# A change to a kernel

A Trainium2 kernel in raw Bass. Each change is traced through the code before it is run; then its result is given, and at the end why.

## The inputs

From the reference program:

~~~python
kernel_name = 'mk_recurrent_d1_jaxref_r8_3ca12a'
~~~

The reference program's inputs, by name, type and shape:

~~~text
L0_attn_x: float32 [8, 512, 128]
L0_attn_ln1_w: float32 [128]
L0_attn_ln1_b: float32 [128]
L0_attn_in_proj_w: float32 [644, 128]
L0_attn_conv_w: float32 [384, 4]
L0_attn_conv_b: float32 [384]
L0_attn_dt_bias: float32 [4]
L0_attn_A_log: float32 [4]
L0_attn_D: float32 [4]
L0_attn_norm_w: float32 [256]
L0_attn_out_proj_w: float32 [128, 256]
L0_attn_ln2_w: float32 [128]
L0_attn_ln2_b: float32 [128]
L0_attn_mlp_w1: float32 [512, 128]
L0_attn_mlp_b1: float32 [512]
L0_attn_mlp_w2: float32 [128, 512]
L0_attn_mlp_b2: float32 [128]
L0_ffn_n1_w: float32 [128]
L0_ffn_n2_w: float32 [128]
L0_ffn_wq: float32 [128, 128]
L0_ffn_wk: float32 [128, 128]
L0_ffn_wv: float32 [128, 128]
L0_ffn_wo: float32 [128, 128]
L0_ffn_qn_w: float32 [8]
L0_ffn_kn_w: float32 [8]
L0_ffn_gate_w: float32 [4, 128]
L0_ffn_e0_up: float32 [256, 128]
L0_ffn_e0_down: float32 [128, 256]
L0_ffn_e1_w1: float32 [256, 128]
L0_ffn_e1_w2: float32 [256, 128]
L0_ffn_e1_down: float32 [128, 256]
L0_ffn_e2_l1: float32 [256, 128]
L0_ffn_e2_l2: float32 [256, 256]
L0_ffn_e2_l3: float32 [256, 256]
L0_ffn_e2_l4: float32 [128, 256]
L0_ffn_e3_down: float32 [128, 128]
L0_ffn_e3_up: float32 [256, 128]
L0_ffn_e3_out: float32 [128, 256]
~~~

## The kernel

This version passes the check below. Parts that the changes do not touch are left out, as marked.

~~~python
from contextlib import ExitStack
import concourse.bass as bass
from concourse import mybir
F32 = mybir.dt.float32
F32R = mybir.dt.float32r
BF16 = mybir.dt.bfloat16
ALU = mybir.AluOpType
ACT = mybir.ActivationFunctionType
AX = mybir.AxisListType
P = 128
B, L, D = 8, 512, 128
T = L // P
# ... lines 13 to 17 left out
G = 4
# ... lines 19 to 21 left out
EPS = 1e-5
EPS_RMS = 1.1920929e-07
# ... lines 24 to 33 stand in the diff
SIGMOID_AT = (8, 10, 13, 14, 15)
JOIN_AT = (16, 17, 19)
# ... lines 36 to 39 left out
for _name, _n in (("qkv", 3 * D), ("x", CONV), ("zdt", DI + NH), ("wo", OC), ("op", 2 * D),
                  ("gate", E), ("e0u", 256), ("e3a", 128), ("e2a", 256), ("w1", 512),
                  ("e3b", 256), ("e2b", 512), ("e2c", 512), ("e1a", 256), ("e1b", 256),
# ... lines 43 to 52 left out
def build(nc, x, weights, vectors, rows, consts, out):
    with ExitStack() as ctx:
        def sb(name, shape, dt=F32):
            return ctx.enter_context(nc.sbuf_tensor("sb_" + name, shape, dt))
        def ps(name, shape, dt=F32):
            return ctx.enter_context(nc.psum_tensor(name, shape, dt))
        per, lead, made = {}, {}, []
        def signal(name, per_round, ahead=0):
            sem = ctx.enter_context(nc.semaphore(name))
            per[sem.name], lead[sem.name] = per_round, ahead
            made.append(sem)
            return sem
        def at(sem, r, k):
            return (r + 2 + lead[sem.name]) * per[sem.name] + k
        W = sb("W", [P, W_TOTAL])
        vec = sb("vec", [P, V_TOTAL])
        row = sb("row", [P, R_TOTAL])
        cst = sb("cst", [P, 5 * P + 16])
        ident = cst[:, 0:P]
        upto = cst[:, P:2 * P]
        after = cst[:, 2 * P:3 * P]
        ones = cst[:, 3 * P:4 * P]
        future = cst[:, 4 * P:5 * P]
        before = cst[:, 5 * P:5 * P + 16].rearrange("p (e f) -> p e f", e=E)
        identb = sb("identb", [P, P], BF16)
        maskb = sb("maskb", [P, P], BF16)
# ... lines 79 to 101 left out
        tokqk = sb("tokqk", [P, T, 2, AH, 32])
        qT = sb("qT", [P, G, L], F32R)
# ... lines 104 to 111 stand in the diff
        ao = sb("ao", [P, T, D])
        aoT = sb("aoT", [P, L])
        xc = sb("xc", [P, 3, L + 3])
        cv = sb("cv", [P, 3, L])
        cm = sb("cm", [P, L])
        xact = sb("xact", [P, 3, L])
        cT = sb("cT", [NS, L])
# ... lines 119 to 159 left out
        h1 = sb("h1", [P, 2, L])
        h3a = sb("h3a", [P, L])
        h3b = sb("h3b", [P, 2, L])
        gs = sb("gs", [P, T, D])
# ... lines 164 to 171 stand in the diff
        wh_loaded = signal("wh_loaded", 0)
        wt_loaded = signal("wt_loaded", 0)
# ... lines 174 to 176 left out
        m_moved = [signal(f"m_moved{g}", 4 * 16) for g in range(G)]
# ... lines 178 to 181 left out
        pool_set = signal("pool_set", 0)
        dve_set = signal("dve_set", 0)
# ... lines 184 to 189 stand in the diff
        z_ps = signal("z_ps", T)
        op_ps = signal("op_ps", 1)
        ot_ps = signal("ot_ps", G - 1)
# ... lines 193 to 196 left out
        x1T_ps = signal("x1T_ps", 1)
        gate_ps = signal("gate_ps", 1)
# ... lines 199 to 209 stand in the diff
        y_ps = signal("y_ps", T)
        hn_ps = signal("hn_ps", T - 1)
# ... lines 212 to 228 left out
        xfT_sb = signal("xfT_sb", 1)
        x1T_sb = signal("x1T_sb", 1)
# ... lines 231 to 237 stand in the diff
        zs_sb = signal("zs_sb", 1)
        dec_sb = signal("dec_sb", 1)
        seg_sb = signal("seg_sb", T)
        p_sb = signal("p_sb", G * UNITS)
        oT_sb = signal("oT_sb", G)
# ... lines 243 to 265 left out
        mx_sb = signal("mx_sb", G * UNITS)
        mhl_sb = signal("mhl_sb", 2 * G)
# ... lines 268 to 286 left out
        pm_sb = signal("pm_sb", G * UNITS)
        xw_sb = signal("xw_sb", T - 1)
# ... lines 289 to 299 stand in the diff
                sp_e.sem_inc(sem, per[sem.name])
            sp_e.dma_start(xin[:], x[0].rearrange("(t p) c -> p t c", p=P)).then_inc(x_loaded, 16)
            sp_e.dma_start(cst[:], consts).then_inc(c_loaded, 16)
            sp_e.dma_start(vec[:], vectors).then_inc(c_loaded, 16)
            sp_e.dma_start(row[:], rows).then_inc(c_loaded, 16)
            sp_e.dma_start(W[:, 0:W_HEAD], weights[:, 0:W_HEAD]).then_inc(wh_loaded, 16)
# ... lines 306 to 316 stand in the diff
                    sp_e.wait_ge(out_stored, at(out_stored, r, 0))
# ... lines 318 to 334 stand in the diff
                        .then_inc(out_stored, 16)
            rnd(-1, False, True, 1)
            with sp_e.Fori(0, B - 2) as r:
# ... lines 338 to 340 left out
            for t in range(T):
                sp_e.wait_ge(last_join, 2 * t + 2)
                sp_e.dma_start(out[B - 1, t * P:(t + 1) * P, :], xres[:, t, :]).then_inc(last_stored, 16)
            sp_e.wait_ge(out_stored, at(out_stored, B - 1, 0))
            sp_e.wait_ge(last_stored, 16 * T)
        @block.tensor
        def _(pe):
            def mm(o, lhsT, rhs, start=True, stop=True):
                return pe.matmul(o, lhsT, rhs, start=start, stop=stop, skip_group_check=True)
# ... lines 350 to 353 left out
            def prep_a(r):
                pe.wait_ge(xab_sb, at(xab_sb, r, 1))
                pe.wait_ge(seg_sb, at(seg_sb, r, T))
# ... lines 357 to 360 left out
            def max_scores_of_four(r, g, part):
                if g == 0 and part == 0:
                    pe.wait_ge(qT_sb, at(qT_sb, r, G))
# ... lines 364 to 376 stand in the diff
                               qT[32 * j:32 * j + 32, g, i * P:(i + 1) * P],
# ... lines 378 to 459 stand in the diff
                for t in range(T):
                    i = pe.transpose(R[3][:, t * P:(t + 1) * P], oT[:, g % 2, t * P:(t + 1) * P], ident)
# ... lines 462 to 468 stand in the diff
                i.then_inc(cum_ps, 1)
            def segments(r, c):
                pe.wait_ge(rs_sb, at(rs_sb, r, c + 1))
                if c == 0:
                    pe.wait_ge(moe_sb, at(moe_sb, r, 4 * E))
                elif c == 1:
                    pe.wait_ge(h_sb, at(h_sb, r, 1))
                else:
                    pe.wait_ge(h_sb, at(h_sb, r, 2 * c - 1))
                mm(R[1][:, :], after, rs[:, c % 2].rearrange("p h t -> p (h t)")).then_inc(seg_ps, 1)
            def scan_inputs(r, c):
                s = slice(c * P, (c + 1) * P)
                pe.wait_ge(conv_sb, at(conv_sb, r, 1))
                pe.wait_ge(c_moved, at(c_moved, r, 16))
                if c == 0:
                    pe.wait_ge(moe_sb, at(moe_sb, r, E))
                else:
                    pe.wait_ge(yT_sb, at(yT_sb, r, c))
                for n in range(3):
                    pe.transpose(R[2][:, n * P:(n + 1) * P], xact[:, n, s], ident)
                mm(R[2][:, 3 * P:4 * P], xact[0:NS, 2, s], cT[:, s]).then_inc(xt_ps, 1)
            def scan_outputs(r, c):
# ... lines 491 to 495 left out
                else:
                    pe.wait_ge(h_sb, at(h_sb, r, 2 * c - 1))
                    pe.wait_ge(ao_sb, at(ao_sb, r, 2 * c))
                    mm(R[3][:, DI:2 * DI], cT[:, s], hst[:], True, False)
                for n in range(2):
                    mm(R[3][:, n * P:(n + 1) * P], xact[:, n, s], diag_d[:, n, :], c == 0 and n == 0, False)
                for h in range(NH):
                    i = mm(R[3][:, h * HP:(h + 1) * HP], wm[:, c % 2, h, :],
                           xdt[:, c % 2, h * HP:(h + 1) * HP], False, True)
                i.then_inc(y_ps, 1)
            def new_state(r, c):
# ... lines 507 to 514 stand in the diff
                pe.wait_ge(gm_sb, at(gm_sb, r, c + 1))
                for n in range(2):
                    i = pe.transpose(R[2][:, n * P:(n + 1) * P], yz[:, c % 2, n * P:(n + 1) * P], ident)
                i.then_inc(yT_ps, 1)
            def ring_free(r, k):
                if k == 0:
                    pe.wait_ge(xfT_sb, at(xfT_sb, r, 1))
                elif k == 1:
                    pe.wait_ge(x1T_sb, at(x1T_sb, r, 1))
                elif k == 2:
                    pe.wait_ge(gate_sb, at(gate_sb, r, 1))
                elif k == 3:
                    pe.wait_ge(x2_sb, at(x2_sb, r, 2))
                elif k - 4 <= 14:
                    pe.wait_ge(act_up, at(act_up, r, k - 3))
                elif k - 4 == 15:
                    pe.wait_ge(mT_sb, at(mT_sb, r, 1))
                elif k - 4 in (16, 17):
                    pe.wait_ge(act_up, at(act_up, r, k - 4))
                elif k - 4 in (18, 19):
                    pe.wait_ge(h1_sb, at(h1_sb, r, k - 21))
# ... lines 536 to 542 stand in the diff
                    pe.wait_ge(act_up, at(act_up, r, ins))
                if len(src) == 1:
                    lhs = [w(name)[:, n * P:(n + 1) * P]]
                else:
                    lhs = [w2(name, 256)[:, kk, n * P:(n + 1) * P] for kk in range(2)]
                for kk, (a, b) in enumerate(zip(lhs, src)):
# ... lines 549 to 558 stand in the diff
                for e, (h, name) in enumerate(((h0, "e0d"), (h1, "e1d"), (h2c, "e2d"), (h3b, "e3d"))):
                    for n in range(2):
                        i = mm(R[(22 + t) % 4][:, e * OC:(e + 1) * OC], h[:, n, t * P:(t + 1) * P],
                               w2(name, OC)[:, n, :], n == 0, n == 1)
                i.then_inc(moe_ps, 1)
            def project_x(r, n):
                pe.wait_ge(qkv_sb, at(qkv_sb, r, n + 1))
                mm(bank(n), w("x")[:, n * P:(n + 1) * P], xaT[:]).then_inc(xbc_ps, 1)
            def project_z(r, n):
# ... lines 568 to 572 left out
                mm(bank(t)[:, 0:DI + NH], xaT[:, t * P:(t + 1) * P], w("zdt")).then_inc(z_ps, 1)
            def stage_b(r, tail, head):
# ... lines 575 to 586 left out
                if head:
                    pe.wait_ge(xbT_sb, at(xbT_sb, r, 0))
                    pe.wait_ge(p_sb, at(p_sb, r, 0))
                    for t in range(T):
                        mm(bank(t)[:, 0:3 * D], xbT[:, t * P:(t + 1) * P], w("qkv")).then_inc(qkv_ps, 1)
# ... lines 592 to 637 left out
                def m_group(g, part):
                    if head:
                        max_scores_of_four(r, g, part)
                x_in = [xfT[:]]
# ... lines 642 to 652 left out
                if tail:
                    up(r, 8, "e3b", 1, [h3a[:]])
                    up(r, 9, "e2b", 0, [h2a[:, 0], h2a[:, 1]], 5)
                m_group(1, 0)
                if tail:
                    up(r, 10, "e2b", 1, [h2a[:, 0], h2a[:, 1]])
                    up(r, 11, "w1", 2, [x1T[:]])
                m_group(1, 1)
# ... lines 661 to 681 stand in the diff
                    for t in range(T):
                        for n in range(4):
                            i = mm(R[0][:, t * P:(t + 1) * P], hm[:, n, t * P:(t + 1) * P],
# ... lines 685 to 705 stand in the diff
            def stage_a(r):
                scan_inputs(r, 0)
                for e in range(G * UNITS):
                    g, u = e // UNITS, e % UNITS
# ... lines 710 to 751 stand in the diff
                pe.sem_inc(sem, per[sem.name])
# ... lines 753 to 768 left out
        def _(act):
            def evac_qkv(r):
                act.wait_ge(lo_sb, at(lo_sb, r, 0))
                act.wait_ge(pv_ps, at(pv_ps, r, 0))
                for t in range(T):
                    act.wait_ge(qkv_ps, at(qkv_ps, r, t + 1))
                    act.activation(qk[:, t].rearrange("p a h d -> p (a h d)"), bank(t)[:, 0:2 * D], ACT.Copy)
# ... lines 776 to 788 stand in the diff
                    act.wait_ge(ot3_ps, at(ot3_ps, r, 1))
                else:
                    act.wait_ge(ot_ps, at(ot_ps, r, g - 1 if g else 0))
                act.activation(oT[:, g % 2, :], R[0][:, :], ACT.Copy).then_inc(oT_sb, 1)
# ... lines 793 to 809 left out
            def hidden(r, k, dst, func, bias=0.0):
                act.wait_ge(up_ps, at(up_ps, r, k + 1 if k < 15 else k))
                act.activation(dst, R[k % 4][:, :], func, bias=bias).then_inc(act_up, 1)
            def inverse_root(r, src, steps, sig, scale, which):
# ... lines 814 to 816 left out
                act.activation(steps[:, 1, :], steps[:, 0, :], ACT.Exp, scale=-0.5).then_inc(sig, 1)
            def evac_xc(r, n):
                act.wait_ge(xbc_ps, at(xbc_ps, r, n + 1))
                act.activation(xc[:, n, 3:L + 3], bank(n), ACT.Copy).then_inc(xc_sb, 1)
            def evac_z(r, n):
                t = (3, 0, 1, 2)[n]
                act.wait_ge(z_ps, at(z_ps, r, n + 1))
                act.activation(zraw[:, t, :], bank(t)[:, 0:DI + NH], ACT.Copy).then_inc(z_sb, 1)
            def stage_b(r, tail, head):
# ... lines 826 to 831 left out
                if tail:
                    act.wait_ge(aoT_ps, at(aoT_ps, r, 1))
                    act.activation(aoT[:], R[0][:, :], ACT.Copy).then_inc(aoT_sb, 1)
# ... lines 835 to 853 left out
                if head:
# ... lines 855 to 860 left out
                    act.activation(rqk[:, 2], rqk[:, 1], ACT.Exp, scale=-0.5).then_inc(rqk_sb, 1)
# ... lines 862 to 872 left out
                if head:
# ... lines 874 to 883 left out
                    act.activation(sp[:, 2], sp[:, 1], ACT.Exp, scale=-1.0).then_inc(spe_sb, 1)
                if tail:
                    act.wait_ge(gate_sb, at(gate_sb, r, 6))
                    act.wait_ge(wts_sb, at(wts_sb, r, 0))
                    act.activation(gt[:, 5], gt[:, 4], ACT.Exp).then_inc(gexp_sb, 1)
                if head:
                    act.wait_ge(e_ps, at(e_ps, r, 0))
                    for g in range(G):
                        act.wait_ge(qkT_ps, at(qkT_ps, r, 2 * g + 1))
                        act.activation(qT[:, g, :], bank(2 * g % 4), ACT.Copy).then_inc(qT_sb, 1)
                if tail:
                    act.wait_ge(moe_ps, at(moe_ps, r, 0))
                    act.wait_ge(pv_ps, at(pv_ps, r, 0))
# ... lines 897 to 913 left out
                if head:
# ... lines 915 to 917 left out
                    act.wait_ge(y_ps, at(y_ps, r, 0))
                    act.wait_ge(c_moved, at(c_moved, r, 0))
                    act.activation(xact[:], cv[:], ACT.Silu).then_inc(conv_sb, 1)
                if tail:
                    act.wait_ge(h1_sb, at(h1_sb, r, 0))
                    act.wait_ge(y_ps, at(y_ps, r, 0))
                    hidden(r, 16, h1a[:, 0], ACT.Silu)
                    hidden(r, 17, h1a[:, 1], ACT.Silu)
                if head:
# ... lines 927 to 938 stand in the diff
                act.activation(gs[:], x2[:], ACT.Exp, scale=-1.0).then_inc(gs_sb, 1)
# ... lines 940 to 946 left out
            def stage_a(r, tail):
# ... lines 948 to 952 left out
                act.activation(dec[:].rearrange("p a c h -> p (a c h)"), S[0][:, 0, 0:48],
                               ACT.Exp).then_inc(dec_sb, 1)
                for e in range(G * UNITS):
# ... lines 956 to 961 left out
                    if u == (2 if g == 0 else 1):
                        act.wait_ge(seg_ps, at(seg_ps, r, g + 1))
                        act.wait_ge(wm_sb, at(wm_sb, r, g - 1))
                        act.activation(es[:, g % 2].rearrange("p h t -> p (h t)"), R[1][:, :],
# ... lines 966 to 973 stand in the diff
                        evac_a(r)
# ... lines 975 to 977 left out
                evac_values(r, G - 1)
            for sem in act_sems:
                act.sem_inc(sem, per[sem.name])
            for sem in (ry_sb, r2_sb, r3_sb, aoT_sb, x2ss_sb, xfT_sb, x1T_sb, gexp_sb, act_up, gs_sb):
                act.sem_inc(sem, per[sem.name])
# ... lines 983 to 985 left out
            act.activation(neg_a[:], row[:, R_ALOG:R_ALOG + NH], ACT.Exp).then_inc(act_set, 1)
# ... lines 987 to 999 left out
        def _(dve):
# ... lines 1001 to 1003 left out
            def values(r, g, turned, done):
# ... lines 1005 to 1009 left out
                tt(ao[:, :, 32 * g:32 * g + 32].rearrange("p t (j d) -> p t j d", j=4),
                   view[:, :, :, 0:HD], rden[:].unsqueeze(3).broadcast_to([P, T, 4, HD]),
# ... lines 1012 to 1035 stand in the diff
                    dve.wait_ge(conv_act, at(conv_act, r, n + 1))
                else:
                    dve.wait_ge(conv_dve, at(conv_dve, r, (TAPS - 1) * n + 2 - k))
                stt(out=cv[:, n], in0=xc[:, n, k:k + L], scalar=vcol(V_CONVW + TAPS * n + k), in1=cv[:, n],
                    op0=ALU.mult, op1=ALU.add).then_inc(conv_dve, 1)
            def stats(r):
# ... lines 1042 to 1046 left out
                dve.sem_inc(dve_passed, 1)
# ... lines 1048 to 1060 left out
            def gate_logits(r):
                flat = [gt[:, n].rearrange("p t e -> p (t e)") for n in range(12)]
                dve.wait_ge(gate_ps, at(gate_ps, r, 1))
                dve.tensor_copy(flat[0], R[2][:, 0:T * E]).then_inc(gate_sb, 1)
                yield
                dve.wait_ge(gate_sb, at(gate_sb, r, 1))
                tt(flat[1], flat[0], flat[0], ALU.is_equal).then_inc(gate_sb, 1)
                yield
                ts(flat[2], flat[0], FMAX, -FMAX, ALU.min, ALU.max).then_inc(gate_sb, 1)
                yield
                dve.wait_ge(gate_sb, at(gate_sb, r, 3))
                tt(flat[3], flat[2], flat[1], ALU.mult).then_inc(gate_sb, 1)
                yield
                dve.wait_ge(gate_sb, at(gate_sb, r, 4))
                dve.tensor_reduce(g1[:, 0, :], gt[:, 3], AX.X, ALU.max).then_inc(gate_sb, 1)
# ... lines 1076 to 1080 left out
            def gate_weights(r):
                prob = gt[:, 6]
                dve.wait_ge(gexp_sb, at(gexp_sb, r, 1))
                dve.tensor_reduce(g1[:, 1, :], gt[:, 5], AX.X, ALU.add).then_inc(wts_sb, 1)
# ... lines 1085 to 1107 left out
                dve.tensor_reduce(gt[:, 7], gq[:, 0], AX.X, ALU.add).then_inc(wts_sb, 1)
# ... lines 1109 to 1163 left out
            def stage_b(r, tail, head):
# ... lines 1165 to 1173 left out
                if tail:
# ... lines 1175 to 1179 left out
                    dve.sem_inc(dve_passed, 1)
# ... lines 1181 to 1204 left out
                if head:
# ... lines 1206 to 1211 left out
                    flat = sq[:].rearrange("p t a h d -> p t (a h d)")
                    tt(flat, flat, wqk[:].rearrange("p a h d -> p (a h d)").unsqueeze(1)
                       .broadcast_to([P, T, 2 * D]), ALU.mult).then_inc(nqk_sb, 1)
# ... lines 1215 to 1218 left out
                for a in range(2):
                    if head:
                        parts = tokqk[:, :, a, :, 0:2 * HD * (1 + a)]
                        dve.tensor_copy(
                            parts.rearrange("p t h (n d) -> p t h n d", d=HD)[:, :, :, ::1 + a].bitcast(F32R),
                            sq[:, :, a].unsqueeze(3).broadcast_to([P, T, AH, 2, HD])).then_inc(nqk_sb, 1)
# ... lines 1225 to 1243 left out
                if head:
                    dve.wait_ge(e_ps, at(e_ps, r, 0))
                    for g in range(G):
                        dve.wait_ge(qkT_ps, at(qkT_ps, r, 2 * g + 2))
                        dve.tensor_copy(kT[:, g, :], bank((2 * g + 1) % 4)).then_inc(kT_sb, 1)
                    dve.wait_ge(xc_sb, at(xc_sb, r, 3))
# ... lines 1250 to 1256 stand in the diff
                        if m >= WEIGHTS_FROM:
                            next(weights, None)
# ... lines 1259 to 1271 left out
                if tail:
                    for n in range(2):
                        dve.wait_ge(up_ps, at(up_ps, r, 18 + n))
                        dve.wait_ge(act_up, at(act_up, r, 16 + n))
# ... lines 1276 to 1313 left out
            def scan_products(r, c):
                dve.wait_ge(xt_ps, at(xt_ps, r, c + 1))
                dve.wait_ge(y_ps, at(y_ps, r, c - 1))
                dve.wait_ge(xw_sb, at(xw_sb, r, c - 1 if c >= 2 else 0))
                dve.wait_ge(hn_ps, at(hn_ps, r, c - 1 if c >= 2 else 0))
                tt(xdt[:, c % 2, :].rearrange("p (h d) -> p h d", h=NH),
                   R[2][:, 0:DI].rearrange("p (h d) -> p h d", h=NH),
                   dt[:, c, :].unsqueeze(2).broadcast_to([P, NH, HP]), ALU.mult).then_inc(xdt_sb, 1)
                dve.tensor_copy(btok[:, c % 2, :], R[2][:, DI:DI + NS])
                tt(gm[:, c % 2, :], R[2][:, 3 * P:4 * P], upto, ALU.mult).then_inc(gm_sb, 1)
            def scan_weights(r, c):
                dve.wait_ge(seg_sb, at(seg_sb, r, c + 1))
                dve.wait_ge(gm_sb, at(gm_sb, r, c + 1))
                dve.wait_ge(y_ps, at(y_ps, r, c - 1))
                tt(wm[:, c % 2], es[:, c % 2], gm[:, c % 2, :].unsqueeze(1).broadcast_to([P, NH, P]),
                   ALU.mult).then_inc(wm_sb, 1)
            def scan_combine(r, c):
                dve.wait_ge(y_ps, at(y_ps, r, c + 1))
# ... lines 1332 to 1398 left out
            for n in range(2):
                ts(diag_d[:, n, :], ident, vcol(V_DCH + n), None, ALU.mult).then_inc(dve_set, 1)
# ... lines 1401 to 1418 left out
        def _(pool):
            tt, ts = pool.tensor_tensor, pool.tensor_scalar
            def first_norms(r, step):
                var = mv[:, :, 1]
                if step == 0:
# ... lines 1424 to 1426 left out
                    pool.sem_inc(pool_passed, 1)
# ... lines 1428 to 1430 left out
                elif step == 1:
# ... lines 1432 to 1436 left out
                    pool.sem_inc(pool_passed, 1)
# ... lines 1438 to 1447 left out
            def stage_b(r, tail, head):
# ... lines 1449 to 1452 left out
                if head:
                    pool.wait_ge(xc_sb, at(xc_sb, r, 3))
                    pool.wait_ge(conv_sb, at(conv_sb, r, 0))
                    pool.sem_inc(pool_passed, 1)
# ... lines 1457 to 1459 left out
                    for i, k in enumerate((2, 1, 0)):
                        tap = V_CONVW + 4 * n + k
                        if i:
                            pool.wait_ge(conv_pool, at(conv_pool, r, 2 * i + 1))
                            pool.sem_inc(pool_passed, 1)
# ... lines 1465 to 1468 left out
            def decays(r, c, tail):
# ... lines 1470 to 1473 left out
                tt(rs[:, c % 2], upto.unsqueeze(1).broadcast_to([P, NH, P]),
                   dta[:, c, :].unsqueeze(2).broadcast_to([P, NH, P]), ALU.mult).then_inc(rs_sb, 1)
            def stage_a(r, tail):
                decays(r, 0, tail)
                for e in range(G * UNITS):
# ... lines 1479 to 1487 stand in the diff
                        pool.wait_ge(dec_sb, at(dec_sb, r, 1))
                        pool.wait_ge(hn_ps, at(hn_ps, r, g - 1 if g >= 2 else 0))
                        tt(xw[:, g % 2, :].rearrange("p (h d) -> p h d", h=NH),
                           xdt[:, g % 2, :].rearrange("p (h d) -> p h d", h=NH),
                           dec[:, 1, g, :].unsqueeze(2).broadcast_to([P, NH, HP]),
# ... lines 1493 to 1497 left out
            for sem in pool_sems:
                pool.sem_inc(sem, per[sem.name])
            for sem in (x1b_sb,):
                pool.sem_inc(sem, per[sem.name])
# ... lines 1502 to 1506 left out
            pool.memset(va[:], 0.0).then_inc(pool_set, 1)
# ... lines 1508 to 1510 left out
            pool.memset(va[:, :, :, HD:HD + 1], 1.0).then_inc(pool_set, 1)
# ... lines 1512 to 1519 left out
def kernel(**inputs):
# ... lines 1521 to 1525 left out
    def halves(m, n):
        return np.concatenate([m[i * P:(i + 1) * P] for i in range(n)], axis=1)
    proj = a["attn_in_proj_w"].T
    blocks = {
# ... lines 1530 to 1551 left out
    def cols(v, n=1):
# ... lines 1553 to 1559 left out
    at = np.arange(P)
# ... lines 1561 to 1573 left out
~~~

## The check

Each version is built for the chip and then run in the instruction-level simulator with its race detector on. The run must end, and the outputs must be finite and agree with the reference within bounds. A version can fail by a data race, a semaphore race, a deadlock, NaN or inf, wrong values, a read of memory that it has not written, or a refusal by the build. The simulator fills memory that was never written with NaN and refuses most reads of bytes that still belong to an earlier tile.

## Change 1, to the kernel above

~~~diff
--- before.py
+++ after.py
@@ -24,10 +24,9 @@
 FMAX = 3.4028234663852886e38
 NEG = -1e30
 EXP_LN = "natural_log_exp_and_others"
-UNIT = ((512, 512, (0, 1)), (512, 512, (2, 3)), (384, 512, (0, 1)), (384, 512, (2, 3)),
-        (256, 256, (0, 1, 2, 3)), (128, 256, (0, 1, 2, 3)))
+UNIT = ((0, 512),), ((0, 512),), ((0, 384),), ((0, 384),), ((0, 256), (256, 128)), ((0, 256), (256, 128))
 UNITS = len(UNIT)
-MAX_AT = {e: 2 * UNITS + e for e in range(2 * UNITS)}
+MAX_AT = {e: 3 * UNITS + e for e in range(UNITS)}
 LAST_MAX = max(MAX_AT)
 TAP_AT = {0: (0, 2), 2: (0, 1), 4: (0, 0), 6: (1, 2), 7: (1, 1), 8: (1, 0)}
 WEIGHTS_FROM = 5
@@ -104,8 +103,8 @@
         kT = sb("kT", [P, G, L], F32R)
         va = sb("va", [P, T, AH, 32])
         mx = sb("mx", [P, T, G, 4])
-        mhl = sb("mhl", [P, G, T, 4, 2])
-        mT = sb("mT", [8, 2, L], F32R)
+        mhl = sb("mhl", [P, T, G, 4, 2])
+        mT = sb("mT", [16, 2, L], F32R)
         pr = sb("pr", [P, 4, 2, L])
         oT = sb("oT", [P, 2, L])
         rden = sb("rden", [P, T, 4])
@@ -164,8 +163,6 @@
         S_all = ps("S", [P, 4, L])
         S = [S_all[:, 2 * i:2 * i + 2, :] for i in range(2)]
         R = [ps(f"R{i}", [P, L]) for i in range(4)]
-        S_flat = [p.rearrange("p b n -> p (b n)") for p in S]
-        pr_flat = [pr[:, i].rearrange("p b n -> p (b n)") for i in range(4)]
         def bank(i):
             return S_all[:, i, :]
         c_loaded = signal("c_loaded", 0)
@@ -184,6 +181,7 @@
         act_set = signal("act_set", 0)
         pool_passed = signal("pool_passed", 0)
         dve_passed = signal("dve_passed", 0)
+        sp_passed = signal("sp_passed", 0)
         made.clear()
         qkv_ps = signal("qkv_ps", T)
         xbc_ps = signal("xbc_ps", 3)
@@ -199,11 +197,9 @@
         up_ps = signal("up_ps", 19)
         qkT_ps = signal("qkT_ps", 2 * G)
         s_ps = signal("s_ps", G * UNITS)
-        mT_ps = signal("mT_ps", G)
+        mT_ps = signal("mT_ps", G // 2)
         e_ps = signal("e_ps", G * UNITS)
         pv_ps = signal("pv_ps", G * UNITS)
-        s_half_ps = signal("s_half_ps", 2 * (G - 2))
-        e_half_ps = signal("e_half_ps", 2 * G)
         cum_ps = signal("cum_ps", 1)
         seg_ps = signal("seg_ps", T)
         xt_ps = signal("xt_ps", T)
@@ -231,7 +227,7 @@
         gexp_sb = signal("gexp_sb", 1)
         spe_sb = signal("spe_sb", 1)
         qT_sb = signal("qT_sb", G)
-        mT_sb = signal("mT_sb", G)
+        mT_sb = signal("mT_sb", G // 2)
         act_up = signal("act_up", 17)
         conv_act = signal("conv_act", 2)
         conv_sb = signal("conv_sb", 1)
@@ -289,11 +285,12 @@
         rn_sb = signal("rn_sb", 8, 1)
         pool_sems = made[:]
         block = ctx.enter_context(nc.Block())
-        def score_pair(e):
-            return e % 2 if e > LAST_MAX + 2 else 1
-        def blocks(flat, u, n=None):
-            cols, stride, heads = UNIT[u]
-            return flat.rearrange("p (h n) -> p h n", n=stride)[:, 0:len(heads), 0:n or cols]
+        def pair_of_exp(e):
+            return e % 2 if e > LAST_MAX + 1 else 1
+        def cols_of(u):
+            return UNIT[u][-1][0] + UNIT[u][-1][1]
+        def heads_of(u):
+            return (0, 1) if u % 2 == 0 else (2, 3)
         @block.sync
         def _(sp_e):
             for sem in (x_loaded, xres_loaded, c_moved, *m_moved, out_stored):
@@ -306,11 +303,10 @@
             sp_e.dma_start(W[:, W_HEAD:W_TOTAL], weights[:, W_HEAD:W_TOTAL]).then_inc(wt_loaded, 16)
             sp_e.sem_inc(xres_loaded, 16)
             sp_e.sem_inc(out_stored, 16)
-            def move_maxima(r, g):
-                sp_e.wait_ge(mT_sb, at(mT_sb, r, g + 1))
+            def move_maxima(g):
                 for j in range(4):
                     sp_e.dma_start(qT[32 * j + 24:32 * j + 26, g, :].bitcast(F32),
-                                   mT[2 * j:2 * j + 2, g % 2, :].bitcast(F32))\
+                                   mT[8 * (g % 2) + 2 * j:8 * (g % 2) + 2 * j + 2, g // 2, :].bitcast(F32))\
                         .then_inc(m_moved[g], 16)
             def rnd(r, tail, head, nxt):
                 if tail:
@@ -318,17 +314,21 @@
                     sp_e.dma_start(xres[:], x[r].rearrange("(t p) c -> p t c", p=P))\
                         .then_inc(xres_loaded, 16)
                 if head:
-                    move_maxima(r, 0)
-                    move_maxima(r, 1)
+                    sp_e.wait_ge(mT_sb, at(mT_sb, r, 1))
+                    move_maxima(0)
+                    move_maxima(1)
+                    sp_e.wait_ge(y_ps, at(y_ps, r, 0))
+                    sp_e.sem_inc(sp_passed, 1)
                     sp_e.wait_ge(conv_sb, at(conv_sb, r, 1))
-                    sp_e.wait_ge(y_ps, at(y_ps, r, 0))
                     sp_e.dma_start(cT[:], xact[NS:2 * NS, 2, :]).then_inc(c_moved, 16)
                     sp_e.wait_ge(xn_sb, at(xn_sb, r, 1))
+                    sp_e.sem_inc(sp_passed, 1)
                     sp_e.wait_ge(xab_sb, at(xab_sb, r, 0))
                     sp_e.dma_start(xin[:], x[nxt].rearrange("(t p) c -> p t c", p=P))\
                         .then_inc(x_loaded, 16)
-                    move_maxima(r, 2)
-                    move_maxima(r, 3)
+                    sp_e.wait_ge(mT_sb, at(mT_sb, r, 2))
+                    move_maxima(2)
+                    move_maxima(3)
                 if tail and head:
                     sp_e.wait_ge(og_sb, at(og_sb, r, 3))
                     sp_e.dma_start(out[r].rearrange("(t p) c -> p t c", p=P), xres[:])\
@@ -364,13 +364,12 @@
                     pe.wait_ge(kT_sb, at(kT_sb, r, G))
                 else:
                     pe.wait_ge(mx_sb, at(mx_sb, r, UNITS * g + 2 * part))
-                sizes = ((0, 512),), ((0, 384),), ((0, 256), (256, 128))
-                first = sizes[part][0][1] - P
-                ends = sizes[part][-1][0] + sizes[part][-1][1]
+                blocks = UNIT[2 * part]
+                first, ends = blocks[0][1] - P, cols_of(2 * part)
                 for j in range(4):
                     mm(bank(j)[:, first:ends].rearrange("p (i n) -> p i n", n=P), identb[:],
                        maskb[:].unsqueeze(1).broadcast_to([P, (ends - first) // P, P]), True, False)
-                for at_col, n in sizes[part]:
+                for at_col, n in blocks:
                     i = n // P - 1
                     for j in range(4):
                         o = mm(bank(j)[:, at_col:at_col + n],
@@ -378,82 +377,65 @@
                                kT[32 * j:32 * j + 32, g, 0:n], False, True)
                 o.then_inc(s_ps, 2)
             def mask_scores(r, m):
-                n, stride, heads = UNIT[m % UNITS]
-                i = n // P - 1
-                if m == 2 * UNITS:
+                u = m % UNITS
+                first, ends = UNIT[u][0][1] - P, cols_of(u)
+                if m == 3 * UNITS:
                     pe.wait_ge(dec_sb, at(dec_sb, r, 1))
                 else:
                     pe.wait_ge(mx_sb, at(mx_sb, r, m))
-                out = S[0].rearrange("p b (h n) -> p b h n", n=stride)
                 for b in range(2):
-                    mm(out[:, b, :, i * P:(i + 1) * P], identb[:],
-                       maskb[:].unsqueeze(1).broadcast_to([P, L // stride, P]), True, False)
-            def max_scores(r, m, half):
+                    mm(S[0][:, b, first:ends].rearrange("p (i n) -> p i n", n=P), identb[:],
+                       maskb[:].unsqueeze(1).broadcast_to([P, (ends - first) // P, P]), True, False)
+            def max_scores(r, m):
                 g, u = m // UNITS, m % UNITS
-                n, stride, heads = UNIT[u]
-                i = n // P - 1
-                if u < 4:
-                    heads = UNIT[u ^ 1][2]
-                per_bank = L // stride
-                if u >= 4 and half == 0:
-                    pe.wait_ge(s_half_ps, at(s_half_ps, r, 2 * (g - 2) + u - 3))
-                out = S[0].rearrange("p b (h n) -> p b h n", n=stride)
-                for b in range(2):
-                    j = 32 * heads[b * per_bank + half]
-                    o = mm(out[:, b, half, 0:n], qT[j:j + 32, g, i * P:(i + 1) * P], kT[j:j + 32, g, 0:n],
-                           False, True)
-                o.then_inc(s_half_ps if half else s_ps, 1)
-            def turn_maxima(r, g, o):
-                pe.wait_ge(mhl_sb, at(mhl_sb, r, 2 * g + 2))
-                if g >= 2:
-                    pe.wait_ge(seg_sb, at(seg_sb, r, g))
+                for at_col, n in UNIT[u]:
+                    i = n // P - 1
+                    for b in range(2):
+                        j = 32 * heads_of(u + 1)[b]
+                        o = mm(S[0][:, b, at_col:at_col + n], qT[j:j + 32, g, i * P:(i + 1) * P],
+                               kT[j:j + 32, g, 0:n], False, True)
+                o.then_inc(s_ps, 1)
+            def turn_maxima(r, pair, o):
+                pe.wait_ge(mhl_sb, at(mhl_sb, r, 4 * pair + 4))
+                if pair:
+                    pe.wait_ge(seg_sb, at(seg_sb, r, 2))
                 for t in range(T):
-                    i = pe.transpose(o[0:8, t * P:(t + 1) * P],
-                                     mhl[:, g, t].rearrange("p j x -> p (j x)"), ident)
+                    i = pe.transpose(o[0:16, t * P:(t + 1) * P],
+                                     mhl[:, t, 2 * pair:2 * pair + 2].rearrange("p g j x -> p (g j x)"), ident)
                 i.then_inc(mT_ps, 1)
-            def exp_scores(r, e, halves=(0, 1)):
+            def exp_scores(r, e):
                 g, u = e // UNITS, e % UNITS
-                n, stride, heads = UNIT[u]
-                if 0 not in halves:
-                    pass
-                elif e == 0:
-                    pe.wait_ge(mx_sb, at(mx_sb, r, 2 * UNITS))
-                elif score_pair(e) == 1 == score_pair(e - 1):
+                if e == 0:
+                    pe.wait_ge(mx_sb, at(mx_sb, r, 3 * UNITS))
+                elif e <= LAST_MAX + 1:
                     pe.wait_ge(p_sb, at(p_sb, r, e))
-                elif score_pair(e - 2) == 1 and score_pair(e) == 0:
-                    pe.wait_ge(mx_sb, at(mx_sb, r, 4 * UNITS))
+                elif e == LAST_MAX + 2:
+                    pe.wait_ge(mx_sb, at(mx_sb, r, G * UNITS))
                 else:
                     pe.wait_ge(p_sb, at(p_sb, r, e - 1))
                 if u == 0:
                     pe.wait_ge(m_moved[g], at(m_moved[g], r, 64))
-                per_bank = L // stride
-                out = S[score_pair(e)].rearrange("p b (h n) -> p b h n", n=stride)
-                for h in range(per_bank):
-                    if h not in halves:
-                        continue
-                    if h:
-                        pe.wait_ge(e_half_ps, at(e_half_ps, r, 2 * g + u - 3))
+                for at_col, n in UNIT[u]:
                     for b in range(2):
-                        j = 32 * heads[b * per_bank + h]
-                        o = mm(out[:, b, h, 0:n], kT[j:j + 32, g, L - n:L - n + P], qT[j:j + 32, g, L - n:L])
-                    o.then_inc(e_half_ps if h < per_bank - 1 else e_ps, 1)
-            def weigh_values(r, e, units=1):
+                        j = 32 * heads_of(u)[b]
+                        o = mm(S[pair_of_exp(e)][:, b, at_col:at_col + n], kT[j:j + 32, g, L - n:L - n + P],
+                               qT[j:j + 32, g, L - n:L])
+                o.then_inc(e_ps, 1)
+            def weigh_values(r, e):
                 g, u = e // UNITS, e % UNITS
-                n = UNIT[u][0]
-                i = T - n // P
-                pe.wait_ge(pm_sb, at(pm_sb, r, e + units))
-                pe.wait_ge(p_sb, at(p_sb, r, e + units))
+                pe.wait_ge(pm_sb, at(pm_sb, r, e + 2))
+                pe.wait_ge(p_sb, at(p_sb, r, e + 2))
                 if u == 0:
                     if g == 0:
                         pe.wait_ge(moe_sb, at(moe_sb, r, 3 * E))
                     else:
                         pe.wait_ge(oT_sb, at(oT_sb, r, g))
-                for k in range(units):
-                    p = blocks(pr_flat[(e + k) % 4], u + k)
-                    for h, j in enumerate(UNIT[u + k][2]):
-                        o = mm(R[0][32 * j:32 * j + 32, i * P:L], va[:, i, 4 * g + j, :], p[:, h, :],
-                               i == 0, i == T - 1)
-                o.then_inc(pv_ps, units)
+                for at_col, n in UNIT[u]:
+                    i = T - n // P
+                    for j in range(4):
+                        o = mm(R[0][32 * j:32 * j + 32, i * P:L], va[:, i, 4 * g + j, :],
+                               pr[:, (e + j // 2) % 4, j % 2, at_col:at_col + n], i == 0, i == T - 1)
+                o.then_inc(pv_ps, 2)
             def turn_values(r, g):
                 pe.wait_ge(oT_sb, at(oT_sb, r, g + 1))
                 pe.wait_ge(yz_sb, at(yz_sb, r, g + 1))
@@ -462,7 +444,7 @@
                 i.then_inc(ot_ps, 1)
             def cumulate(r):
                 pe.wait_ge(dt_sb, at(dt_sb, r, 15))
-                pe.wait_ge(mx_sb, at(mx_sb, r, 2 * UNITS))
+                pe.wait_ge(mx_sb, at(mx_sb, r, 3 * UNITS))
                 flat = dta[:].rearrange("p c h -> p (c h)")
                 for n, lhs in enumerate((upto, after, ones)):
                     i = mm(S[0][:, 0, 16 * n:16 * n + 16], lhs, flat)
@@ -507,8 +489,8 @@
                 pe.wait_ge(xw_sb, at(xw_sb, r, c + 1))
                 pe.wait_ge(gm_sb, at(gm_sb, r, c + 1))
                 pe.wait_ge(seg_sb, at(seg_sb, r, c + 1))
-                if c >= 1:
-                    pe.wait_ge(mT_sb, at(mT_sb, r, c + 2))
+                if c == 1:
+                    pe.wait_ge(mT_sb, at(mT_sb, r, 2))
                 mm(R[1][0:NS, 0:DI], btok[:, c % 2, :], xw[:, c % 2, :]).then_inc(hn_ps, 1)
             def turn_y(r, c):
                 pe.wait_ge(yz_sb, at(yz_sb, r, c + 1))
@@ -536,7 +518,7 @@
                 elif k - 4 == 20:
                     pe.wait_ge(sv_sb, at(sv_sb, r, 1))
                 else:
-                    pe.wait_ge(mT_sb, at(mT_sb, r, 2))
+                    pe.wait_ge(act_up, at(act_up, r, 17))
             def up(r, k, name, n, src, ins=None):
                 ring_free(r, k)
                 if ins is not None:
@@ -549,10 +531,7 @@
                     i = mm(R[k % 4][:, :], a, b, kk == 0, kk == len(src) - 1)
                 i.then_inc(up_ps, 1)
             def experts_down(r, t, head):
-                if t == 3 and not head:
-                    pe.wait_ge(act_up, at(act_up, r, 17))
-                else:
-                    ring_free(r, 22 + t)
+                ring_free(r, 22 + t)
                 if t == 0:
                     pe.wait_ge(act_up, at(act_up, r, 17))
                     pe.wait_ge(h1_sb, at(h1_sb, r, 2))
@@ -661,21 +640,26 @@
                 if tail:
                     up(r, 12, "w1", 3, [x1T[:]])
                     up(r, 13, "e2c", 0, [h2b[:, 0], h2b[:, 1]], 11)
+                m_group(1, 2)
+                if tail:
                     up(r, 14, "e2c", 1, [h2b[:, 0], h2b[:, 1]])
+                    up(r, 16, "e1a", 0, x_in)
+                m_group(2, 0)
+                if tail:
+                    up(r, 17, "e1a", 1, x_in)
                 if head:
                     ring_free(r, 15)
                     turn_maxima(r, 0, R[3])
-                m_group(1, 2)
-                if tail:
-                    up(r, 16, "e1a", 0, x_in)
-                    up(r, 17, "e1a", 1, x_in)
+                if tail:
                     up(r, 18, "e1b", 0, x_in)
+                m_group(2, 1)
                 if tail:
                     if head:
                         ring_free(r, 19)
                     else:
                         pe.wait_ge(act_up, at(act_up, r, 12))
                     mm(R[19 % 4][:, :], w("e1b")[:, P:2 * P], xfT[:]).then_inc(up_ps, 1)
+                m_group(2, 2)
                 if tail:
                     ring_free(r, 20)
                     pe.wait_ge(act_up, at(act_up, r, 13))
@@ -685,21 +669,19 @@
                                    w("w2")[:, n * D:(n + 1) * D], n == 0, n == 3)
                     i.then_inc(mlp_ps, 1)
                 if head:
-                    ring_free(r, 21)
-                    turn_maxima(r, 1, R[1])
                     cumulate(r)
                 if tail:
                     experts_down(r, 0, head)
                 if head:
                     mask_scores(r, MAX_AT[0])
                     exp_scores(r, 0)
-                    max_scores(r, MAX_AT[0], 0)
+                    max_scores(r, MAX_AT[0])
                 if tail:
                     experts_down(r, 1, head)
                 if head:
                     mask_scores(r, MAX_AT[1])
                     exp_scores(r, 1)
-                    max_scores(r, MAX_AT[1], 0)
+                    max_scores(r, MAX_AT[1])
                 if tail:
                     experts_down(r, 2, head)
                     experts_down(r, 3, head)
@@ -710,42 +692,35 @@
                     if e > 1:
                         if e in MAX_AT:
                             mask_scores(r, MAX_AT[e])
-                        exp_scores(r, e, (0,))
+                        exp_scores(r, e)
                         if e in MAX_AT:
-                            max_scores(r, MAX_AT[e], 1 if u > 3 else 0)
+                            max_scores(r, MAX_AT[e])
+                    if u == 0 and g > 0:
+                        turn_y(r, g - 1)
+                    if u == 1 and g > 0:
+                        weigh_values(r, e - 3)
+                        segments(r, g)
+                        scan_inputs(r, g)
+                    if e == 2:
+                        segments(r, 0)
+                    if u == 3:
+                        weigh_values(r, e - 3)
+                        if g >= 1:
+                            turn_values(r, g - 1)
                     if u == 4:
                         scan_outputs(r, g)
-                        exp_scores(r, e, (1,))
-                        if e in MAX_AT:
-                            max_scores(r, MAX_AT[e], 0)
                     if u == 5:
                         if g < T - 1:
                             new_state(r, g)
                         else:
                             prep_b(r)
-                        exp_scores(r, e, (1,))
-                        if e in MAX_AT:
-                            max_scores(r, MAX_AT[e], 0)
-                    if u == 0 and g > 0:
-                        turn_y(r, g - 1)
-                    if e == 2:
-                        segments(r, 0)
-                    if u in (3, 5):
-                        weigh_values(r, e - 3, 2)
-                    if u in (0, 1) and g > 0:
-                        weigh_values(r, e - 2)
-                    if u == 1 and g > 0:
-                        segments(r, g)
-                        scan_inputs(r, g)
-                    if u == 3 and g >= 1:
-                        turn_values(r, g - 1)
-                    if (g, u) in ((1, 2), (2, 3)):
-                        turn_maxima(r, g + 1, R[1])
+                        weigh_values(r, e - 3)
+                    if (g, u) == (1, 2):
+                        turn_maxima(r, 1, R[1])
                     if (g, u) == (3, 3):
                         prep_a(r)
                 turn_y(r, T - 1)
-                for e in (G * UNITS - 2, G * UNITS - 1):
-                    weigh_values(r, e)
+                weigh_values(r, G * UNITS - 2)
             for sem in pe_sems:
                 pe.sem_inc(sem, per[sem.name])
             for sem in (op_ps, ot3_ps, aoT_ps, wo_ps, xfT_ps, x1T_ps, gate_ps, up_ps, mlp_ps, moe_ps):
@@ -776,13 +751,11 @@
                     act.activation(va[:, t, :, 0:HD],
                                    bank(t)[:, 2 * D:3 * D].rearrange("p (h d) -> p h d", h=AH),
                                    ACT.Copy).then_inc(qkv_sb, 1)
-            def evac_maxima(r, g, o):
-                act.wait_ge(mT_ps, at(mT_ps, r, g + 1))
-                if g < 2:
-                    act.wait_ge(m_moved[g + 2], at(m_moved[g + 2], r, 0))
-                else:
-                    act.wait_ge(m_moved[g - 2], at(m_moved[g - 2], r, 64))
-                act.activation(mT[:, g % 2, :], o[0:8, :], ACT.Copy).then_inc(mT_sb, 1)
+            def evac_maxima(r, pair, o):
+                act.wait_ge(mT_ps, at(mT_ps, r, pair + 1))
+                for g in (2 * pair, 2 * pair + 1):
+                    act.wait_ge(m_moved[g], at(m_moved[g], r, 0))
+                act.activation(mT[:, pair, :], o[0:16, :], ACT.Copy).then_inc(mT_sb, 1)
             def evac_values(r, g):
                 act.wait_ge(pv_ps, at(pv_ps, r, UNITS * (g + 1)))
                 if g == 1:
@@ -927,12 +900,11 @@
                     act.wait_ge(z_sb, at(z_sb, r, T))
                     act.wait_ge(spa_sb, at(spa_sb, r, 1))
                     act.activation(zs, zs, ACT.Silu).then_inc(zs_sb, 1)
-                    evac_maxima(r, 1, R[1])
             def exponentiate(r, e):
                 act.wait_ge(e_ps, at(e_ps, r, e + 1))
                 act.wait_ge(pv_ps, at(pv_ps, r, e - 3))
-                act.activation(blocks(pr_flat[e % 4], e % UNITS), blocks(S_flat[score_pair(e)], e % UNITS),
-                               ACT.Exp).then_inc(p_sb, 1)
+                n = cols_of(e % UNITS)
+                act.activation(pr[:, e % 4, :, 0:n], S[pair_of_exp(e)][:, :, 0:n], ACT.Exp).then_inc(p_sb, 1)
             def negative_exp(r):
                 act.wait_ge(moe_sb, at(moe_sb, r, T * E))
                 act.wait_ge(og_sb, at(og_sb, r, 0))
@@ -966,8 +938,8 @@
                                        ACT.Exp).then_inc(seg_sb, 1)
                     if u == 1 and g > 0:
                         square_y(r, g - 1)
-                    if (g, u) in ((1, 2), (2, 3)):
-                        evac_maxima(r, g + 1, R[1])
+                    if (g, u) == (1, 2):
+                        evac_maxima(r, 1, R[1])
                     if e == 3 and tail:
                         negative_exp(r)
                     if (g, u) == (3, 3):
@@ -1012,24 +984,19 @@
                    ALU.mult).then_inc(done, 1)
             def maxima(r, m):
                 g, u = m // UNITS, m % UNITS
-                n, _, heads = UNIT[u]
+                heads = heads_of(u) if g < 3 else heads_of(u + 1)
+                found = S[u % 2 if g < 3 else 0]
                 dve.wait_ge(s_ps, at(s_ps, r, m + 1))
-                if g < 2 and u >= 4:
-                    found = S_all[:, :, 0:256] if u == 4 else S_all[:, :, 256:384]
-                elif g < 2:
-                    found = blocks(S_flat[u % 2], u)
-                else:
-                    found = blocks(S_flat[0], u)
-                    if u < 4:
-                        heads = UNIT[u ^ 1][2]
-                dve.tensor_reduce(mx[:, n // P - 1, g, heads[0]:heads[-1] + 1], found, AX.X, ALU.max,
-                                  negate=True).then_inc(mx_sb, 1)
+                for at_col, n in UNIT[u]:
+                    o = dve.tensor_reduce(mx[:, n // P - 1, g, heads[0]:heads[1] + 1],
+                                          found[:, :, at_col:at_col + n], AX.X, ALU.max, negate=True)
+                o.then_inc(mx_sb, 1)
             def split_maxima(r, g):
                 dve.wait_ge(mx_sb, at(mx_sb, r, UNITS * (g + 1)))
-                dve.wait_ge(mT_ps, at(mT_ps, r, g + 1 - G))
-                dve.tensor_copy(mhl[:, g, :, :, 0].bitcast(F32R), mx[:, :, g, :]).then_inc(mhl_sb, 1)
+                dve.wait_ge(mT_ps, at(mT_ps, r, g // 2 - 1))
+                dve.tensor_copy(mhl[:, :, g, :, 0].bitcast(F32R), mx[:, :, g, :]).then_inc(mhl_sb, 1)
                 dve.wait_ge(mhl_sb, at(mhl_sb, r, 2 * g + 1))
-                tt(mhl[:, g, :, :, 1], mx[:, :, g, :], mhl[:, g, :, :, 0],
+                tt(mhl[:, :, g, :, 1], mx[:, :, g, :], mhl[:, :, g, :, 0],
                    ALU.subtract).then_inc(mhl_sb, 1)
             def conv_tap(r, n, k):
                 if k == TAPS - 2:
@@ -1250,7 +1217,7 @@
                     dve.wait_ge(conv_sb, at(conv_sb, r, 0))
                     time = time_steps(r)
                     weights = gate_weights(r) if tail else iter(())
-                    for m in range(2 * UNITS):
+                    for m in range(3 * UNITS):
                         maxima(r, m)
                         if m > 0:
                             next(time, None)
@@ -1479,9 +1446,15 @@
                     g, u = e // UNITS, e % UNITS
                     pool.wait_ge(p_sb, at(p_sb, r, e + 1))
                     pool.sem_inc(pool_passed, 1)
-                    keep = blocks(pr_flat[e % 4], u, P)
+                    keep = pr[:, e % 4, :, 0:cols_of(u)]
+                    pattern = [[0, 2], [1, P]]
+                    if len(UNIT[u]) == 2:
+                        keep = pr[:, e % 4].rearrange("p b (i n) -> p b i n", n=2 * P)[:, :, :, 0:P]
+                        pattern = [[0, 2], [0, 2], [1, P]]
+                    else:
+                        keep = keep[:, :, 0:P]
                     pool.affine_select(out=keep, in_=keep, compare_op=ALU.is_ge, fill=0.0, base=0,
-                                       pattern=[[0, len(UNIT[u][2])], [1, P]], channel_multiplier=-1)\
+                                       pattern=pattern, channel_multiplier=-1)\
                         .then_inc(pm_sb, 1)
                     if u == 2 and g < T - 1:
                         pool.wait_ge(xdt_sb, at(xdt_sb, r, g + 1))
~~~

### Trace

1. Hunks in order.
   - UNIT becomes column lists, with MAX_AT = {0:18, …, 5:23} and LAST_MAX = 5.
   - mhl becomes [P,T,G,4,2] and mT becomes [16,2,L]; S_flat and pr_flat go.
   - sp_passed is new. mT_ps and mT_sb go from 4 to 2 per round. s_half_ps and e_half_ps go.
   - pair_of_exp, cols_of and heads_of replace score_pair and blocks.
   - SP: move_maxima handles two groups per wait, with waits reordered.
   - PE: max_scores_of_four, mask_scores, max_scores, turn_maxima, exp_scores, weigh_values, cumulate, new_state, ring_free, experts_down, and both stage schedules.
   - ACT: evac_maxima per pair; exponentiate reads S[pair_of_exp(e)].
   - DVE: maxima, split_maxima, and 18 maxima in stage_b.
   - Pool: the affine_select pattern.

2. Do shapes agree? Units 0 and 1 are 512 columns, 2 and 3 are 384, 4 and 5 are 256 plus 128 (ends at 384). Each head has one 2 KiB bank of S, so 512 fp32 fit. For part 2, first = 256-128 = 128 and ends = 384, so the mask covers columns 128..383: the diagonal of the 256 block and the whole 128 block. This is right, and the two blocks are disjoint.

3. Stage_b maxima, g = 0..2. PE waits `mx_sb` at 6g + 2*part: 0 (by kT_sb), 2, 4, then 6, up to 16 for (2,2). DVE reads S[u%2] after `s_ps` m+1, and one four-head matmul set increments by 2. DVE reads u = 0 from banks 0,1 (heads 0,1) and u = 1 from banks 2,3 (heads 2,3). For u = 4 two reductions run and only the last increments; both are on DVE's strict FIFO queue. `cumulate` then waits 18, so bank 0 is free. Closed.

4. Group 3 maxima. `mask_scores(18)` waits dec_sb, so ACT has read S[0][:,0,0:48]. For m = 19..23 it waits mx_sb m. max_scores uses heads_of(u+1), and maxima for g = 3 uses heads_of(u+1) with S[0]. These agree, and every head gets each block: m = 18 takes heads 2,3 and m = 19 takes 0,1.

5. Is mT fully written before it is moved? turn_maxima writes o[0:16] from an [P,16] view (g,j,x), after mhl_sb 4*pair+4. evac copies 16 partitions. The DMA takes rows 8*(g%2)+2j of slot g//2, which matches that order. Overwriting mT waits for m_moved of the previous round on both groups. Pair 1 in R[1] is issued at e = 8, after segments(1) at e = 7 and seg_sb 2; new_state(1) waits mT_sb 2. Closed on printed lines. The call sites of split_maxima are left out.

6. SP order: the two moves wait mT_sb 1; the later pair waits mT_sb 2. exp_scores for g = 2 waits m_moved[2], and at e = 12 PE has already issued the pair-1 transposes at e = 8. No circle shows.

7. weigh_values: e = 3 weighs 0,1; e = 5 weighs 2,3; e = 7 weighs 4,5; the tail weighs 22,23. exponentiate(e) waits pv_ps e-3: e = 4 needs 1 (has 2), e = 6 needs 3 (has 4), e = 8 needs 5 (has 6). pr slots are (e + j//2)%4 against writes at e%4. Pool masks [0:128] and, for units 4 and 5, columns 256..383; these are the diagonal blocks. Fine.

8. Is S reused only after ACT has read it? pair_of_exp: `e % 2 if e > LAST_MAX + 1 else 1`. For e = 0..6 the pair is 1. For e = 7, 7 > 6 so 7%2 = 1: pair 1. For e = 8 it is 0, for e = 9 it is 1.
   Waits: e = 1..6 take p_sb e, so the previous reader is done. e = 7 hits `elif e == LAST_MAX + 2` and waits only `mx_sb` 24. That guards S[0], but e = 7 writes S[1], whose last reader is exponentiate(6), which signals p_sb 7. e = 8 waits p_sb 7 on pair 0; e = 9 waits p_sb 8, which covers e = 7.

9. Does another wait order e = 7 behind exponentiate(6)? Between exp_scores(6) and exp_scores(7), PE issues `turn_y(r, 0)` (u = 0, g = 1), with waits yz_sb 1 and gm_sb 1. The printed inputs of that path are y_ps 1 (scan_outputs at e = 4) and seg_sb 1 (ACT at e = 2), all before exponentiate(6). square_y(0) on ACT comes at e = 7. The lines of scan_combine past its first wait are left out, but its printed inputs need nothing from ACT at e = 6. mx_sb 24 follows s_ps 24, issued at e = 5, and does not involve p_sb 7. At u = 1 exp_scores stands before weigh_values(4), whose wait is p_sb 6 anyway. u = 1 has no m_moved wait.
   The earlier weigh_values(2) at e = 5 waits p_sb 4. Hence nothing printed gives p_sb 7 before the write.

10. What collides: exponentiate(6) reads S[1][:,:,0:512], banks 2 and 3. PE at e = 7 writes S[1][:,b,0:512] with two start matmuls over the same banks. The Trainium skill's PSUM page says TensorE writing while ScalarE reads one bank and quadrant is not arbitrated and raises a collision. ACT starts on e_ps 7, while PE needs only two short transposes before writing, so an overlap is also plausible in time.

11. Is it masked by parity elsewhere? No: LAST_MAX = max(MAX_AT) = 5, so LAST_MAX + 2 = 7 is odd. The mx_sb branch would suit a first pair-0 unit, but unit 8 is that one. The fault recurs every round with a stage_a.

12. Forecast: a data race on S[1] between exponentiate(6) on ACT and exp_scores(7) on PE. It is unordered on every schedule. Wrong values could follow, but the detector should meet the race first. Other places closed on the printed lines; the remaining doubt is the omitted DVE lines that feed yz_sb.

Verdict before the run: it fails with a data race (chance of passing: 10 in 100).

### Result

The version failed with a data race.

~~~text
PsumBankConflict: PSUM bank conflict (core 0): PE WRITE(S) and the earlier PE WRITE(S) both use PSUM bank 2, partitions 0-31, and nothing orders them: the earlier instruction is PE instruction #207 and engine PE is only synchronized with PE instructions through #201. PSUM collision: two Tensor Engine matmuls from different row tiles (stationary operands at SBUF partitions 0 and 64, tiling mode 32x128) write the same PSUM bank quadrant (partitions 0-127 and 0-127) without ordering. The PE array runs different row tiles of one tiling mode concurrently; on trn2 this is NRT error 1004 (PSUM_COLLISION) at 4 or more fp32 columns per matmul and silently wrong sums at 1-2 columns.
Prior Instruction I-513 :  PE Matmult wait:S[m_moved1]>=128 out=[dt.float32@S_set+1024:[[2048, 128], [1, 512]]] in=[dt.float32r@sb_qT_set+512:[[2048, 32], [1, 512]], dt.float32r@sb_kT_set+512:[[2048, 32], [1, 128]]] start_tensor_calc=True stop_tensor_calc=True tile_size=(32, 128) tile_position=(0, 0) 
Current Instruction I-520 :  PE Matmult wait:S[mx_sb]>=48 out=[dt.float32@S_set+1024:[[2048, 128], [1, 512]]] in=[dt.float32r@sb_qT_set+131584:[[2048, 32], [1, 512]], dt.float32r@sb_kT_set+131584:[[2048, 32], [1, 128]]] start_tensor_calc=True stop_tensor_calc=True tile_size=(32, 128) tile_position=(64, 0) 
~~~

## Trying a fix

Step 8 found this: unit 7's write of S bank 2 waits only for `mx_sb>=48`, count 24 at r = -1, while unit 6's PE write there (I-513) is unordered. Unit 7 needs `p_sb` 7; unit 8, first on pair 0, needs `mx_sb` 24.

~~~diff
--- before.py
+++ after.py
@@ -408,7 +408,7 @@
                 if e == 0:
                     pe.wait_ge(mx_sb, at(mx_sb, r, 3 * UNITS))
-                elif e <= LAST_MAX + 1:
+                elif e <= LAST_MAX + 2:
                     pe.wait_ge(p_sb, at(p_sb, r, e))
-                elif e == LAST_MAX + 2:
+                elif e == LAST_MAX + 3:
                     pe.wait_ge(mx_sb, at(mx_sb, r, G * UNITS))
                 else:
~~~

Unit 7 now waits for `p_sb` 7, so unit 6 is written and read before S[1] is reused. Unit 8 takes `mx_sb` 24, which closes the last maxima on S[0]; unit 9 waits for `p_sb` 8, past unit 7. `exponentiate(6)` needs only `pv_ps` 3, which unit 5 has supplied, so no circle appears. The remaining risk is the left-out DVE calls and a second fault that the first one hid. Chance of passing: 85 in 100.

The patched version passed the check.

The run confirms that `p_sb` 7 before unit 7 clears the report; the patched version was not run on a chip. The patch cures the fault: unit 7 cannot start before `exponentiate(6)` has read S[1]. Moving `pair_of_exp`'s threshold and both waits of the failing version one unit earlier is another candidate. The two shifted conditions were not tested apart. `exponentiate(6)` "needs only `pv_ps` 3" is false: it also waits `e_ps` 7, which PE's unit 6 supplies before unit 7, so there is still no circle. "Step 8 found this" is too broad: step 8 found the misplaced wait but set it against ACT's read, and the PE write is first named by the message.

## Why change 1 failed

By the message and the Trainium skill's PSUM page, different row tiles must not write one bank quadrant concurrently. In the starting kernel the mx branch, tied to `score_pair(e) == 0`, fell on unit 14, the first on pair 0; unit 13, still on pair 1, waited `p_sb` 13.

A chip could meet this fault: where unit 7's write and ACT's read in `exponentiate(6)` overlap in time the page gives error 1004.

The trace in hindsight. The verdict was right, though step 12 named another pair of instructions than the one reported. Step 8 decided it, and it holds. Steps 10 and 12 are incomplete: they name only ACT's read in `exponentiate(6)`, while the message reports two matmuls, both on PE. The ACT pair lacks the same order by the printed lines; no run shows it reported, and the patched version orders it too, since `p_sb` 7 is signalled by that read. Step 9 left open whether unseen DVE lines feeding `yz_sb` supply an order; the message settles that they do not give PE one past #201. Step 5 left the `split_maxima` call sites unread; the patched version's pass shows no fault there.

To carry over. When a schedule changes where a buffer rotation begins, list slot, last writer and last reader for the units around the switch, and check that each wait frees the slot actually written. For PSUM, include earlier TensorE writes from other row tiles.
